# A change to a kernel

A Trainium2 kernel in Tile for eight cores. Each change is traced through the code before it is run; then its result is given, and at the end why.

## The inputs

From the reference program:

~~~python
kernel_name = 'mk_xattn_seq_d2_seqx_r4_8bc5f0'
~~~

The reference program's inputs, by name, type and shape, before any split over the cores:

~~~text
x: bfloat16 [16, 112, 256]
ctx_768: bfloat16 [16, 375, 192]
L0_xattn_ln1_g: bfloat16 [4, 256]
L0_xattn_ln1_b: bfloat16 [4, 256]
L0_xattn_w_qkv: bfloat16 [4, 256, 3072]
L0_xattn_w_sa_o: bfloat16 [4, 1024, 256]
L0_xattn_b_sa_o: bfloat16 [4, 256]
L0_xattn_ln2_g: bfloat16 [4, 256]
L0_xattn_ln2_b: bfloat16 [4, 256]
L0_xattn_w_q: bfloat16 [4, 256, 1024]
L0_xattn_w_kv: bfloat16 [4, 192, 2048]
L0_xattn_w_ca_o: bfloat16 [4, 1024, 256]
L0_xattn_b_ca_o: bfloat16 [4, 256]
L0_xattn_ln3_g: bfloat16 [4, 256]
L0_xattn_ln3_b: bfloat16 [4, 256]
L0_xattn_w_ff1: bfloat16 [4, 256, 1024]
L0_xattn_b_ff1: bfloat16 [4, 1024]
L0_xattn_w_ff2: bfloat16 [4, 1024, 256]
L0_xattn_b_ff2: bfloat16 [4, 256]
L1_xattn_W_proj: bfloat16 [192, 256]
L1_xattn_b_proj: bfloat16 [256]
L1_xattn_g_state: bfloat16 [256]
L1_xattn_beta_state: bfloat16 [256]
L1_xattn_g_input: bfloat16 [256]
L1_xattn_beta_input: bfloat16 [256]
L1_xattn_g_out: bfloat16 [256]
L1_xattn_beta_out: bfloat16 [256]
L1_xattn_W_u: bfloat16 [512, 256]
L1_xattn_b_u: bfloat16 [256]
L1_xattn_W_r: bfloat16 [512, 256]
L1_xattn_b_r: bfloat16 [256]
L1_xattn_W_n: bfloat16 [512, 256]
L1_xattn_b_n: bfloat16 [256]
~~~

## The kernel

This version passes the check below.

~~~python
import concourse.bass as bass
from concourse import mybir
from concourse.masks import make_identity
F = mybir.dt.float32
B = mybir.dt.bfloat16
AF = mybir.ActivationFunctionType
ALU = mybir.AluOpType
DEPTH, NB, N, S, D, CT, H, DH, MLP = 4, 2, 112, 375, 256, 192, 16, 64, 1024
INNER = H * DH
CH = 125
PADQ = 16
EPS = 1e-5
HP, LP = 60, -200
RLO, RHI = 1e-15, 1e15
def input_shard_spec():
    m = ("core_a", "core_b", "hbm")
    return {"x": (m, None, None), "ctx_768": (m, None, None)}
class Rot:
    def __init__(self, tiles):
        self.t, self.i = tiles, -1
    def next(self):
        self.i += 1
        return self.t[self.i % len(self.t)]
def kernel(tc, ins, outs):
    nc = tc.nc
    out = outs[0]
    L0 = lambda k: ins["L0_xattn_" + k]
    L1 = lambda k: ins["L1_xattn_" + k]
    kp = tc.sbuf_pool(name="keep", bufs=1)
    with kp as kp:
        K = {}
        with tc.sbuf_pool(name="const", bufs=1) as cp, tc.sbuf_pool(name="wp", bufs=1) as wp, \
                tc.sbuf_pool(name="wk", bufs=2) as wk, tc.psum_pool(name="ps", bufs=1) as pp:
            fast(tc, ins, L0, L1, K, kp, cp, wp, wk, pp)
        bad = nc.values_load(K["flag"][0:1, 0:1])
        with tc.If(bad != 0, preferred_fallthrough_block=False):
            with tc.sbuf_pool(name="sw", bufs=1) as wp, tc.sbuf_pool(name="sk", bufs=2) as wk, \
                    tc.psum_pool(name="sps", bufs=2) as pp:
                slow(tc, ins, L0, L1, K, wp, wk, pp)
        res, every = K["res"], K["every"]
        with tc.collective(replica_groups=[list(range(8))], shared_outs=[every[:]], sems=1) as cc:
            (recv,) = cc.sems
            cc.remote_dma_broadcast_einops(every[:], res[:].rearrange("p b d -> p (b d)"), remote_sem=recv, repeat="R p f -> S p R f")
            cc.wait_inc(recv, 16, acquire=[every[:]])
        nc.sync.dma_start(out=out.rearrange("(r b) n d -> n r b d", b=NB), in_=every[:].rearrange("p r (b d) -> p r b d", b=NB))
def fast(tc, ins, L0, L1, K, kp, cp, wp, wk, pp):
        nc = tc.nc
        def s_t():
            return pp.tile([128, 512], F, name="sc", tag="sc", bufs=3)
        def mm_t():
            return pp.tile([128, 512], F, name="ch", tag="ch", bufs=3)
        def f_t():
            return pp.tile([128, 512], F, name="fl", tag="fl", bufs=2)
        def o_t(shape, dt=F):
            return pp.tile(shape, dt, name="ch", tag="ch", bufs=3)
        ident = K["ident"] = kp.tile([128, 128], B, name="ident")
        make_identity(nc, ident[:])
        warm = kp.tile([1, 1], F, name="warm")
        nc.vector.memset(warm[:], 0.0)
        nc.scalar.activation(warm[:], warm[:], AF.Exp)
        mhalf = K["mhalf"] = kp.tile([128, 1], F, name="mhalf")
        nc.gpsimd.memset(mhalf[:], -0.5)
        xr0 = K["xr0"] = kp.tile([N, NB, D], B, name="xr0")
        cx = cp.tile([CH, NB, 3, CT], B, name="cx")
        nc.sync.dma_start(out=xr0[:], in_=ins["x"].rearrange("b n d -> n b d"))
        nc.sync.dma_start(out=cx[:, 0], in_=ins["ctx_768"][0].rearrange("(c p) d -> p c d", p=CH))
        lnp = [("ln1_g", 8), ("ln1_b", 8)]
        rest = [("ln2_g", 8), ("ln2_b", 8), ("ln3_g", 8), ("ln3_b", 8), ("b_ff1", 32), ("b_proj", 2), ("g_state", 2),
                ("beta_state", 2), ("g_input", 2), ("beta_input", 2), ("b_r", 2)]
        pidx = {}
        def load_rows(ks, name):
            n = sum(c for _, c in ks)
            prow = cp.tile([n, 128], B, name="prow" + name)
            pt = kp.tile([128, n], F, name="par" + name)
            r = 0
            for k, c in ks:
                src = L0(k).rearrange("l (k p) -> (l k) p", p=128) if c >= 8 else L1(k).rearrange("(k p) -> k p", p=128)
                nc.sync.dma_start(out=prow[r:r + c, :], in_=src)
                pidx[k] = (pt, r)
                r += c
            return prow, pt, n
        def turn_rows(prow, pt, n):
            tp = o_t([128, 128], B)
            nc.tensor.transpose(tp[:, 0:n], prow[:], ident[0:n, 0:n])
            nc.vector.tensor_copy(pt[:], tp[:, 0:n])
        def pcol(k, i, n=1):
            t, r = pidx[k]
            return t[:, r + i:r + i + n]
        K["pcol"] = pcol
        rowsA = load_rows(lnp, "a")
        KK = {"sa_o": 8, "q": 2, "ca_o": 8, "ff1": 2, "ff2": 8}
        W = {}
        def load_qkv(l):
            W["qkv", l] = w = wp.tile([128, 2, 3 * INNER], B, name="w_qkv", bufs=2)
            src = L0("w_qkv")[l].rearrange("(k p) n -> p k n", p=128)
            for j in range(3):
                nc.sync.dma_start(out=w[:, :, j * INNER:(j + 1) * INNER], in_=src[:, :, j * INNER:(j + 1) * INNER])
        def load_kv(l):
            W["kv", l] = wkv[l % 2]
            src = L0("w_kv")[l]
            nc.sync.dma_start(out=wkv[l % 2][:, 0, :], in_=src[0:128, :])
            nc.sync.dma_start(out=wkv[l % 2][0:64, 1, :], in_=src[128:192, :])
        def load_w(nm, l):
            w = L0("w_" + nm)[l]
            W[nm, l] = wp.tile([128, KK[nm], w.shape[1]], B, name="w_" + nm)
            nc.sync.dma_start(out=W[nm, l][:], in_=w.rearrange("(k p) n -> p k n", p=128))
        used = {}
        def after(nm, l):
            used[nm, l] = used.get((nm, l), 0) + 1
            if used[nm, l] == NB and l + 1 < DEPTH:
                load_w(nm, l + 1)
        wkv = [cp.tile([128, 2, 2 * INNER], B, name=f"wkv{i}") for i in range(2)]
        nc.vector.memset(wkv[0][64:128, 1, :], 0.0)
        for hf in range(2):
            cs = slice(hf * INNER, (hf + 1) * INNER)
            nc.sync.dma_start(out=wkv[0][:, 0, cs], in_=L0("w_kv")[0][0:128, cs])
            nc.sync.dma_start(out=wkv[0][0:64, 1, cs], in_=L0("w_kv")[0][128:192, cs])
            if hf == 0:
                load_qkv(0)
        W["kv", 0] = wkv[0]
        nc.sync.dma_start(out=cx[:, 1], in_=ins["ctx_768"][1].rearrange("(c p) d -> p c d", p=CH))
        bias3 = K["bias3"] = {}
        bias1 = K["bias1"] = {}
        def load_bias3(k):
            bias3[k] = kp.tile([N, DEPTH * D], B, name="bc_" + k)
            nc.sync.dma_start(out=bias3[k][:], in_=L0(k).rearrange("l d -> (l d)").partition_broadcast(N))
        load_w("sa_o", 0)
        load_bias3("b_sa_o")
        rowsB = load_rows(rest, "b")
        load_w("q", 0)
        load_w("ca_o", 0)
        load_bias3("b_ca_o")
        load_w("ff1", 0)
        load_w("ff2", 0)
        load_bias3("b_ff2")
        load_qkv(1)
        nc.vector.memset(wkv[1][64:128, 1, :], 0.0)
        load_kv(1)
        for k in ("g_out", "beta_out", "b_proj"):
            bias1[k] = kp.tile([128, D], B, name="bc1_" + k)
            nc.sync.dma_start(out=bias1[k][:], in_=L1(k)[:].partition_broadcast(128))
        turn_rows(*rowsA)
        xs = []
        for b in range(NB):
            x = wk.tile([N, D], F, name=f"x{b}", tag=f"x{b}", bufs=2)
            nc.vector.tensor_copy(x[:], xr0[:, b])
            xs.append(x)
        ctxT = K["ctxT"] = kp.tile([128, 2, 768], B, name="ctxT")
        nc.vector.memset(ctxT[64:128, 1, :], 0.0)
        for b in range(NB):
            nc.vector.memset(ctxT[:, :, b * 384 + S:(b + 1) * 384], 0.0)
        def ctx_T(b):
            for c in range(3):
                t0 = b * 384 + c * CH
                tp = o_t([128, 256], B)
                nc.tensor.transpose(tp[:, 0:CH], cx[:, b, c, 0:128], ident[0:CH, 0:CH])
                nc.tensor.transpose(tp[0:64, 128:128 + CH], cx[:, b, c, 128:192], ident[0:CH, 0:CH])
                nc.vector.tensor_copy(ctxT[:, 0, t0:t0 + CH], tp[:, 0:CH])
                nc.scalar.copy(ctxT[0:64, 1, t0:t0 + CH], tp[0:64, 128:128 + CH])
        def rot(n, shape, name, dt=B, pad=None, ones=None, eng=nc.gpsimd):
            ts = []
            for i in range(n):
                t = cp.tile(shape, dt, name=f"{name}{i}")
                if pad is not None:
                    eng.memset(t[(slice(None),) + pad], 0.0)
                if ones is not None:
                    nc.gpsimd.memset(t[(slice(None),) + ones], 1.0)
                ts.append(t)
            return Rot(ts)
        hTs = [rot(3, [128, 2 * N + PADQ], f"hT{b}", pad=(slice(2 * N, None),)) for b in range(NB)]
        aTs = [rot(2, [128, 8 * N + PADQ], f"aT{b}", pad=(slice(8 * N, None),)) for b in range(NB)]
        qbs = [Rot([cp.tile([128, 16 * N], B, name=f"qb{b}{i}") for i in range(2)]) for b in range(NB)]
        for b in range(NB):
            nc.vector.memset(qbs[b].t[0][:], 0.0)
            for i in range(8):
                nc.gpsimd.memset(qbs[b].t[1][:, i * 2 * N:(i + 1) * 2 * N], 0.0)
        ks_ = [rot(1, [128, 8 * N + PADQ], f"ks{b}", pad=(slice(8 * N, None),)) for b in range(NB)]
        vss = [rot(1, [N, H, DH + 1], f"vs{b}", ones=(slice(None), slice(DH, None))) for b in range(NB)]
        e1s = [rot(3, [N, 4 * N + PADQ], f"e1{b}", pad=(slice(4 * N, None),)) for b in range(NB)]
        e2s = [rot(3, [CH, 12 * N + PADQ], f"e2{b}", pad=(slice(12 * N, None),)) for b in range(NB)]
        kTs = [cp.tile([128, 8, 384], B, name=f"kT{b}") for b in range(NB)]
        vcs = [cp.tile([CH, 3, H, DH + 1], B, name=f"vc{b}") for b in range(NB)]
        ctx_T(0)
        for b in range(NB):
            nc.gpsimd.memset(kTs[b][:, :, S:384], 0.0)
            nc.gpsimd.memset(vcs[b][:, :, :, DH:DH + 1], 1.0)
        def ln_stats(x):
            st = wk.tile([N, 6], F, name="st", bufs=4)
            mv = wk.tile([N, 2], F, name="mv", bufs=4)
            rs = wk.tile([N, 1], F, name="rs", bufs=4)
            nc.vector.bn_stats(st[:], x)
            nc.vector.bn_aggr(mv[:], st[:])
            nc.vector.tensor_scalar_add(mv[:, 1:2], mv[:, 1:2], EPS)
            nc.gpsimd.tensor_tensor(rs[:], mv[:, 1:2], mhalf[0:N], op=ALU.pow)
            return mv, rs
        def ln_T(b, x, g, bt, l):
            with tc.high_priority(offset=HP):
                mv, rs = ln_stats(x[:])
                xn = wk.tile([N, D], B, name="xn", bufs=4)
                nc.vector.tensor_scalar(xn[:], x[:], mv[:, 0:1], rs[:], op0=ALU.subtract, op1=ALU.mult)
                return t_affine(b, xn, g, bt, l)
        def t_affine(b, xn, g, bt, l):
            hT = hTs[b].next()
            tp = o_t([128, 2, N], B)
            for k in range(2):
                nc.tensor.transpose(tp[:, k], xn[:, k * 128:(k + 1) * 128], ident[0:N, 0:N])
            for k in range(2):
                nc.vector.tensor_scalar(hT[:, k * N:(k + 1) * N], tp[:, k], pcol(g, 2 * l + k), pcol(bt, 2 * l + k),
                                        op0=ALU.mult, op1=ALU.add)
            return hT
        def ev(eng, o, i):
            if eng == "v":
                nc.vector.tensor_copy(o, i)
            else:
                nc.scalar.copy(o, i)
        def proj_T(w, hT, dst, engs, c0=0, bd=False):
            for g in range(2):
                ps = mm_t()
                for j in range(4):
                    m = g * 4 + j
                    for k in range(2):
                        nc.tensor.matmul(ps[:, j * N:(j + 1) * N], w[:, k, c0 + m * 128:c0 + (m + 1) * 128],
                                         hT[:, k * N:(k + 1) * N], start=k == 0, stop=k == 1)
                if bd:
                    d4 = dst[:, g * 8 * N:(g + 1) * 8 * N].rearrange("p (a i n) -> p a i n", i=2, n=N)
                    p3 = ps[:, 0:4 * N].rearrange("p (a n) -> p a n", n=N)
                    ev("v", d4[0:64, :, 0], p3[0:64])
                    ev("a", d4[64:128, :, 1], p3[64:128])
                else:
                    ev(engs[g % len(engs)], dst[:, g * 4 * N:(g + 1) * 4 * N], ps[:, 0:4 * N])
                yield 0.46
        def norm_group(O, attn, j, b, i):
            rc = rall[:, b, i * H + j * 4:i * H + j * 4 + 4]
            nc.vector.reciprocal(rc, O[0:N, :, DH])
            nc.vector.tensor_tensor(attn[:, j * 256:(j + 1) * 256].rearrange("p (h d) -> p h d", d=DH),
                                    O[0:N, :, 0:DH], rc.unsqueeze(2).to_broadcast([N, 4, DH]), op=ALU.mult)
        def attn_T(attn, aT, g, eng):
            tp = o_t([128, 4, N], B)
            for j in range(4):
                c = (g * 4 + j) * 128
                nc.tensor.transpose(tp[:, j], attn[:, c:c + 128], ident[0:N, 0:N])
            ev(eng, aT[:, g * 4 * N:(g + 1) * 4 * N].rearrange("p (a n) -> p a n", n=N), tp[:])
        def self_attn(b, q, kk, vs, aT, i):
            attn = wk.tile([N, INNER], B, name=f"attn{b}", bufs=2)
            for j in range(4):
                ps = s_t()
                e = e1s[b].next()
                for pl in range(2):
                    p = j * 2 + pl
                    nc.tensor.matmul(ps[:, pl * 2 * N:(pl + 1) * 2 * N], kk[:, p * N:p * N + 128],
                                     q[:, p * 2 * N:(p + 1) * 2 * N], start=True, stop=True)
                nc.scalar.activation(e[:, 0:4 * N], ps[0:N, 0:4 * N], AF.Exp, scale=0.125)
                O = o_t([128, 4, DH + 1])
                for hh in range(4):
                    nc.tensor.matmul(O[:, hh], e[:, hh * N:hh * N + 128], vs[:, j * 4 + hh], start=True, stop=True)
                norm_group(O, attn, j, b, i)
                yield 0.37
                if j % 2:
                    attn_T(attn, aT, j // 2, "a")
                    yield 0.23
        def cross_attn(b, q, kT, vc, aT, i):
            attn = wk.tile([N, INNER], B, name=f"attn{b}", bufs=2)
            for j in range(4):
                e = e2s[b].next()
                for u in range(3):
                    ps = s_t()
                    for v in range(2):
                        pl, c = (u * 2 + v) // 3, (u * 2 + v) % 3
                        p = j * 2 + pl
                        nc.tensor.matmul(ps[:, v * 2 * N:(v + 1) * 2 * N], kT[:, p, c * CH:c * CH + 128],
                                         q[:, p * 2 * N:(p + 1) * 2 * N], start=True, stop=True)
                    nc.scalar.activation(e[:, u * 4 * N:(u + 1) * 4 * N], ps[0:CH, 0:4 * N], AF.Exp, scale=0.125)
                    yield 0.23
                O = o_t([128, 4, DH + 1])
                for hh in range(4):
                    for c in range(3):
                        cc = (((hh // 2) * 3 + c) * 2 + hh % 2) * N
                        nc.tensor.matmul(O[:, hh], e[:, cc:cc + 128], vc[:, c, j * 4 + hh], start=c == 0, stop=c == 2)
                norm_group(O, attn, j, b, i)
                yield 0.4
                if j % 2:
                    attn_T(attn, aT, j // 2, "v")
                    yield 0.23
        def out_proj(aT, w, xb, b, xh=None):
            ps = mm_t()
            for k in range(8):
                nc.tensor.matmul(ps[:, 0:D], aT[:, k * N:k * N + 128], w[:, k], start=k == 0, stop=k == 7)
            if xh is not None:
                nc.vector.tensor_tensor(xh[:], ps[0:N, 0:D], xb[:], op=ALU.add)
            x = wk.tile([N, D], F, name=f"x{b}", tag=f"x{b}", bufs=2)
            nc.vector.tensor_tensor(x[:], ps[0:N, 0:D], xb[:], op=ALU.add)
            return x
        def add_bias(x, k, l):
            xb = wk.tile([N, D], F, name="xb", bufs=3)
            nc.gpsimd.tensor_tensor(xb[:], x[:], bias3[k][:, l * D:(l + 1) * D], op=ALU.add)
            return xb
        def kv_proj(l, b, w):
            kT, vc = kTs[b], vcs[b]
            for m in range(8):
                ps = f_t()
                for k in range(2):
                    nc.tensor.matmul(ps[:, 0:S], w[:, k, m * 128:(m + 1) * 128], ctxT[:, k, b * 384:b * 384 + S],
                                     start=k == 0, stop=k == 1)
                ev("a", kT[:, m, 0:S], ps[:, 0:S])
            for c in range(3):
                for hf in range(2):
                    ps = f_t()
                    for k in range(2):
                        t0 = b * 384 + c * CH
                        nc.tensor.matmul(ps[:], ctxT[:, k, t0:t0 + 128], w[:, k, INNER + hf * 512:INNER + (hf + 1) * 512],
                                         start=k == 0, stop=k == 1)
                    ev("v", vc[:, c, hf * 8:(hf + 1) * 8, 0:DH], ps[0:CH].rearrange("p (h d) -> p h d", d=DH))
        W1 = {}
        hb = cp.tile([128, 2], F, name="hb")
        def load_w1():
            for k in ("W_proj", "W_u", "W_r", "W_n"):
                kk = 2 if k == "W_proj" else 4
                W1[k] = cp.tile([128, kk, D], B, name="w1_" + k)
                if k == "W_proj":
                    nc.gpsimd.memset(W1[k][:], 0.0)
                    nc.sync.dma_start(out=W1[k][:, 0], in_=L1(k)[0:128])
                    nc.sync.dma_start(out=W1[k][0:64, 1], in_=L1(k)[128:192])
                else:
                    nc.sync.dma_start(out=W1[k][:], in_=L1(k).rearrange("(k p) n -> p k n", p=128))
            for i, k in enumerate(("b_u", "b_n")):
                nc.sync.dma_start(out=brow[0:1, i], in_=L1(k)[:].partition_broadcast(1))
            nc.vector.tensor_scalar_mul(hb[:], pcol("b_r", 0, 2), 0.5)
        def chain(b):
            x = xs[b]
            for l in range(DEPTH):
                if b == 0:
                    if 0 < l < DEPTH - 1:
                        load_qkv(l + 1)
                    if l == DEPTH - 2:
                        load_w1()
                w = W["qkv", l]
                hT = ln_T(b, x, "ln1_g", "ln1_b", l)
                xb = add_bias(x, "b_sa_o", l)
                if l == 0:
                    with tc.high_priority(offset=LP // 4):
                        kv_proj(l, b, W["kv", l])
                    if b:
                        load_kv(2)
                yield 0.11
                q, kb, vs = qbs[b].next(), ks_[b].next(), vss[b].next()
                yield from proj_T(w, hT, q, "", bd=True)
                yield from proj_T(w, hT, kb, "av", c0=INNER)
                for hf in range(2):
                    ps = mm_t()
                    for k in range(2):
                        nc.tensor.matmul(ps[:], hT[:, k * N:k * N + 128], w[:, k, 2 * INNER + hf * 512:2 * INNER + (hf + 1) * 512],
                                         start=k == 0, stop=k == 1)
                    ev("v", vs[:, hf * 8:(hf + 1) * 8, 0:DH], ps[0:N].rearrange("p (h d) -> p h d", d=DH))
                    yield 0.53
                aT = aTs[b].next()
                if l == 0 and b == 0:
                    ctx_T(1)
                    turn_rows(*rowsB)
                yield from self_attn(b, q, kb, vs, aT, 2 * l)
                x = out_proj(aT, W["sa_o", l], xb, b)
                after("sa_o", l)
                yield 1.05
                hT = ln_T(b, x, "ln2_g", "ln2_b", l)
                xb = add_bias(x, "b_ca_o", l)
                yield 0.11
                q = qbs[b].next()
                yield from proj_T(W["q", l], hT, q, "", bd=True)
                after("q", l)
                aT = aTs[b].next()
                yield from cross_attn(b, q, kTs[b], vcs[b], aT, 2 * l + 1)
                x = out_proj(aT, W["ca_o", l], xb, b)
                after("ca_o", l)
                yield 1.05
                if l + 1 == DEPTH:
                    with tc.high_priority(offset=LP):
                        tok_proj(b)
                if l + 1 < DEPTH:
                    with tc.high_priority(offset=LP):
                        kv_proj(l + 1, b, W["kv", l + 1])
                    if b == NB - 1 and l + 3 < DEPTH:
                        load_kv(l + 3)
                hT = ln_T(b, x, "ln3_g", "ln3_b", l)
                xb = add_bias(x, "b_ff2", l)
                yield 0.11
                gT = aTs[b].next()
                for g in range(2):
                    ps = mm_t()
                    for j in range(4):
                        m = g * 4 + j
                        for k in range(2):
                            nc.tensor.matmul(ps[:, j * N:(j + 1) * N], W["ff1", l][:, k, m * 128:(m + 1) * 128],
                                             hT[:, k * N:(k + 1) * N], start=k == 0, stop=k == 1)
                    for j in range(4):
                        m = g * 4 + j
                        nc.scalar.activation(gT[:, m * N:(m + 1) * N], ps[:, j * N:(j + 1) * N], AF.Gelu,
                                             bias=pcol("b_ff1", l * 8 + m))
                after("ff1", l)
                yield 0.94
                xh = wk.tile([N, D], B, name="xh") if l == DEPTH - 1 else None
                x = out_proj(gT, W["ff2", l], xb, b, xh)
                after("ff2", l)
                yield 1.05
            yield from final(b, x, xh)
        res = K["res"] = kp.tile([N, NB, D], B, name="res")
        K["every"] = kp.tile([N, 8, NB * D], B, name="every")
        NR = DEPTH * 2 * H + 1
        rall = cp.tile([N, NB, NR], F, name="rall")
        ones = cp.tile([N, 1], B, name="ones")
        nc.vector.memset(ones[:], 1.0)
        tok = [cp.tile([CH, 3, D + 1], B, name=f"tok{b}") for b in range(NB)]
        tokT = [cp.tile([128, 2, 384], B, name=f"tokT{b}") for b in range(NB)]
        orow = cp.tile([128, 128], B, name="orow")
        brow = cp.tile([128, 2, D], B, name="brow")
        def tok_proj(b):
            for m in range(2):
                ps = f_t()
                for k in range(2):
                    nc.tensor.matmul(ps[:, 0:S], W1["W_proj"][:, k, m * 128:(m + 1) * 128], ctxT[:, k, b * 384:b * 384 + S],
                                     start=k == 0, stop=k == 1)
                nc.vector.tensor_scalar_add(tokT[b][:, m, 0:S], ps[:, 0:S], pcol("b_proj", m))
            for c in range(3):
                ps = f_t()
                t0 = b * 384 + c * CH
                for k in range(2):
                    nc.tensor.matmul(ps[:, 0:D], ctxT[:, k, t0:t0 + 128], W1["W_proj"][:, k, :], start=k == 0, stop=k == 1)
                nc.vector.tensor_tensor(tok[b][:, c, 0:D], ps[0:CH, 0:D], bias1["b_proj"][0:CH], op=ALU.add)
        def final(b, x, xh):
            tp = o_t([128, 2, N], B)
            for k in range(2):
                nc.tensor.transpose(tp[:, k], xh[:, k * 128:(k + 1) * 128], ident[0:N, 0:N])
            xT = wk.tile([128, 2, N], B, name="xT")
            nc.vector.tensor_copy(xT[:], tp[:])
            ps = s_t()
            for c in range(3):
                for k in range(2):
                    nc.tensor.matmul(ps[:, c * N:(c + 1) * N], tokT[b][:, k, c * CH:c * CH + 128], xT[:, k],
                                     start=k == 0, stop=k == 1)
            e = e2s[b].next()
            nc.scalar.activation(e[:, 0:3 * N], ps[0:CH, 0:3 * N], AF.Exp, scale=1.0 / 16.0)
            O = o_t([128, D + 1])
            for c in range(3):
                nc.tensor.matmul(O[:], e[:, c * N:c * N + 128], tok[b][:, c], start=c == 0, stop=c == 2)
            psT = ln_T(b, x, "g_state", "beta_state", 0)
            psh = wk.tile([128, 2 * N], B, name="psh")
            nc.gpsimd.tensor_scalar(psh[:], psT[:, 0:2 * N], 0.5, None, op0=ALU.mult)
            pr, pu, pn = (f_t(), s_t()), f_t(), s_t()
            st = wk.tile([N, 6], F, name="st", bufs=4)
            mv = wk.tile([N, 2], F, name="mv", bufs=4)
            rs = wk.tile([N, 1], F, name="rs", bufs=4)
            ee = wk.tile([N, 1], F, name="ee")
            xn = wk.tile([N, D], B, name="xn", bufs=4)
            rc = rall[:, b, NR - 1:NR]
            with tc.high_priority(offset=HP):
                nc.vector.tensor_copy(rc, O[0:N, D:D + 1])
                nc.vector.bn_stats(st[:], O[0:N, 0:D])
                nc.gpsimd.tensor_scalar(ee[:], rc, rc, EPS, op0=ALU.mult, op1=ALU.mult)
                nc.vector.bn_aggr(mv[:], st[:])
                nc.vector.tensor_tensor(mv[:, 1:2], mv[:, 1:2], ee[:], op=ALU.add)
                nc.gpsimd.tensor_tensor(rs[:], mv[:, 1:2], mhalf[0:N], op=ALU.pow)
                nc.vector.tensor_scalar(xn[:], O[0:N, 0:D], mv[:, 0:1], rs[:], op0=ALU.subtract, op1=ALU.mult)
            for m in range(2):
                for k in range(2):
                    nc.tensor.matmul(pr[m][:, 0:N], W1["W_r"][:, k, m * 128:(m + 1) * 128],
                                     psT[:, k * N:(k + 1) * N], start=k == 0, stop=False)
            nc.tensor.matmul(pu[:, 0:D], orow[:], brow[:, 0], start=True, stop=False)
            for k in range(2):
                nc.tensor.matmul(pu[:, 0:D], psT[:, k * N:k * N + 128], W1["W_u"][:, k], start=False, stop=False)
            nc.tensor.matmul(pn[:, 0:D], orow[:], brow[:, 1], start=True, stop=False)
            inT = t_affine(b, xn, "g_input", "beta_input", 0)
            for m in range(2):
                for k in range(2):
                    nc.tensor.matmul(pr[m][:, 0:N], W1["W_r"][:, 2 + k, m * 128:(m + 1) * 128],
                                     inT[:, k * N:(k + 1) * N], start=False, stop=k == 1)
            for k in range(2):
                nc.tensor.matmul(pu[:, 0:D], inT[:, k * N:k * N + 128], W1["W_u"][:, 2 + k], start=False, stop=k == 1)
            for k in range(2):
                nc.tensor.matmul(pn[:, 0:D], inT[:, k * N:k * N + 128], W1["W_n"][:, 2 + k], start=False, stop=False)
            rr = wk.tile([128, 2 * N], F, name="rr")
            rp = hTs[b].next()
            for m in range(2):
                ms = slice(m * N, (m + 1) * N)
                nc.scalar.activation(rr[:, ms], pr[m][:, 0:N], AF.Tanh, bias=hb[:, m:m + 1], scale=0.5)
                nc.vector.scalar_tensor_tensor(rp[:, ms], rr[:, ms], 1.0, psh[:, ms], op0=ALU.add, op1=ALU.mult)
            for k in range(2):
                nc.tensor.matmul(pn[:, 0:D], rp[:, k * N:k * N + 128], W1["W_n"][:, k], start=False, stop=k == 1)
            zu = wk.tile([N, D], F, name="zu")
            nc.scalar.activation(zu[:], pu[0:N, 0:D], AF.Tanh, scale=0.5)
            nc.vector.tensor_scalar(zu[:], zu[:], 0.5, 0.5, op0=ALU.mult, op1=ALU.add)
            ax = wk.tile([N, D], F, name="ax")
            nc.vector.tensor_tensor(ax[:], zu[:], x[:], op=ALU.mult)
            nc.vector.tensor_tensor(ax[:], x[:], ax[:], op=ALU.subtract)
            zn = wk.tile([N, D], F, name="zn")
            with tc.high_priority(offset=HP):
                nc.scalar.activation(zn[:], pn[0:N, 0:D], AF.Tanh)
                nc.vector.tensor_tensor(zn[:], zu[:], zn[:], op=ALU.mult)
                nc.vector.tensor_tensor(zn[:], zn[:], ax[:], op=ALU.add)
                mv, rs = ln_stats(zn[:])
                nc.vector.scalar_tensor_tensor(zn[:], zn[:], mv[:, 0:1], bias1["g_out"][0:N], op0=ALU.subtract, op1=ALU.mult)
                nc.vector.scalar_tensor_tensor(res[:, b], zn[:], rs[:], bias1["beta_out"][0:N], op0=ALU.mult, op1=ALU.add)
            yield 1.0
        nc.gpsimd.memset(orow[:], 0.0)
        nc.gpsimd.memset(orow[0:1], 1.0)
        nc.gpsimd.memset(brow[:], 0.0)
        for b in range(NB):
            nc.gpsimd.memset(tokT[b][:, :, S:384], 0.0)
            nc.gpsimd.memset(tok[b][:, :, D:D + 1], 1.0)
        gens = [chain(b) for b in range(NB)]
        vt = [0.0, 7.0]
        live = [0, 1]
        while live:
            b = min(live, key=lambda i: vt[i])
            try:
                vt[b] += next(gens[b])
            except StopIteration:
                live.remove(b)
        ok = wk.tile([N, NB * NR], F, name="ok")
        rf = rall[:].rearrange("p b r -> p (b r)")
        nc.vector.scalar_tensor_tensor(ok[:], rf, RLO, rf, op0=ALU.max, op1=ALU.is_equal)
        nc.vector.scalar_tensor_tensor(ok[:], rf, RHI, ok[:], op0=ALU.is_le, op1=ALU.mult)
        okr = wk.tile([N, 1], B, name="okr")
        nc.vector.tensor_reduce(okr[:], ok[:], axis=mybir.AxisListType.X, op=ALU.min)
        pf = o_t([128, 8])
        nc.tensor.matmul(pf[0:1, 0:1], okr[:], ones[:], start=True, stop=True)
        flag = K["flag"] = kp.tile([1, 1], mybir.dt.int32, name="flag")
        nc.vector.tensor_scalar(flag[:], pf[0:1, 0:1], N - 0.5, None, op0=ALU.is_lt)
def slow(tc, ins, L0, L1, K, wp, wk, pp):
    nc = tc.nc
    ident, pcol, ctxT, bias3, bias1 = (K[k] for k in ("ident", "pcol", "ctxT", "bias3", "bias1"))
    AX = mybir.AxisListType.X
    def ps():
        return pp.tile([128, 512], F, name="pm", tag="pm")
    def transp(dst, src, n, m):
        t = pp.tile([128, 128], B, name="pt", tag="pt")
        nc.tensor.transpose(t[0:m, 0:n], src, ident[0:n, 0:n])
        nc.vector.tensor_copy(dst, t[0:m, 0:n])
    def load(w, kk, name):
        t = wp.tile([128, kk, w.shape[1]], B, name=name)
        if w.shape[0] % 128:
            nc.vector.memset(t[64:128, kk - 1, :], 0.0)
            for k in range(kk):
                r = min(128, w.shape[0] - k * 128)
                nc.sync.dma_start(out=t[0:r, k], in_=w[k * 128:k * 128 + r])
        else:
            nc.sync.dma_start(out=t[:], in_=w.rearrange("(k p) n -> p k n", p=128))
        return t
    def ln(x, dst):
        st = wk.tile([N, 6], F, name="st")
        mv = wk.tile([N, 2], F, name="mv")
        rs = wk.tile([N, 1], F, name="rs")
        nc.vector.bn_stats(st[:], x)
        nc.vector.bn_aggr(mv[:], st[:])
        nc.vector.tensor_scalar_add(mv[:, 1:2], mv[:, 1:2], EPS)
        nc.gpsimd.tensor_tensor(rs[:], mv[:, 1:2], K["mhalf"][0:N], op=ALU.pow)
        nc.vector.tensor_scalar(dst, x, mv[:, 0:1], rs[:], op0=ALU.subtract, op1=ALU.mult)
    def ln_T(x, g, bt, l, name):
        xn = wk.tile([N, D], B, name="xn")
        ln(x, xn[:])
        hT = wk.tile([128, 2, N], B, name=name)
        for k in range(2):
            transp(hT[:, k], xn[:, k * 128:(k + 1) * 128], N, 128)
            nc.vector.tensor_scalar(hT[:, k], hT[:, k], pcol(g, 2 * l + k), pcol(bt, 2 * l + k), op0=ALU.mult, op1=ALU.add)
        return hT
    def mm(dst, lhs, rhs, kk):
        for k in range(kk):
            nc.tensor.matmul(dst, lhs(k), rhs(k), start=k == 0, stop=k == kk - 1)
    def soft(s, nk, scale, vfun, dst, nd):
        mx = wk.tile([N, 1], F, name="mx")
        sm = wk.tile([N, 1], F, name="sm")
        e = wk.tile([N, 384], B, name="e")
        nc.vector.tensor_reduce(mx[:], s, axis=AX, op=ALU.max)
        nc.vector.tensor_scalar_mul(mx[:], mx[:], -scale)
        nc.scalar.activation(e[:, 0:nk], s, AF.Exp, bias=mx[:], scale=scale, accum_out=sm[:])
        nc.vector.reciprocal(sm[:], sm[:])
        ch = CH if nk == S else nk
        eT = wk.tile([128, 3, N], B, name="eT")
        O = ps()
        for c in range(nk // ch):
            transp(eT[0:ch, c], e[:, c * ch:(c + 1) * ch], N, ch)
        mm(O[0:N, 0:nd], lambda c: eT[0:ch, c], vfun, nk // ch)
        nc.vector.tensor_scalar_mul(dst, O[0:N, 0:nd], sm[:])
    def attn_out(qT, kT, nk, v, w, x, bias):
        a = wk.tile([N, INNER], B, name="a")
        for h in range(H):
            o, p = (h % 2) * 64, h // 2
            s = ps()
            nc.tensor.matmul(s[0:N, 0:nk], qT[o:o + 64, p], kT[o:o + 64, p, 0:nk], start=True, stop=True)
            soft(s[0:N, 0:nk], nk, 0.125, lambda c: v[:, c, h * DH:(h + 1) * DH], a[:, h * DH:(h + 1) * DH], DH)
        aT = wk.tile([128, 8, N], B, name="aT")
        for k in range(8):
            transp(aT[:, k], a[:, k * 128:(k + 1) * 128], N, 128)
        return resid(aT, w, x, bias)
    def resid(aT, w, x, bias):
        o = ps()
        mm(o[0:N, 0:D], lambda k: aT[:, k], lambda k: w[:, k], 8)
        y = wk.tile([N, D], F, name="x", bufs=3)
        nc.vector.tensor_tensor(y[:], o[0:N, 0:D], x[:], op=ALU.add)
        nc.vector.tensor_tensor(y[:], y[:], bias, op=ALU.add)
        return y
    def proj_T(w, hT, c0, name):
        t = wk.tile([128, 8, N], B, name=name)
        for m in range(8):
            o = ps()
            mm(o[:, 0:N], lambda k: w[:, k, c0 + m * 128:c0 + (m + 1) * 128], lambda k: hT[:, k], 2)
            nc.vector.tensor_copy(t[:, m], o[:, 0:N])
        return t
    xs = []
    for b in range(NB):
        x = wk.tile([N, D], F, name="x", bufs=3)
        nc.vector.tensor_copy(x[:], K["xr0"][:, b])
        xs.append(x)
    for l in range(DEPTH):
        bl = lambda k: bias3[k][:, l * D:(l + 1) * D]
        wqkv = load(L0("w_qkv")[l], 2, "wqkv")
        wkv = load(L0("w_kv")[l], 2, "wkv")
        wl = {k: load(L0("w_" + k)[l], kk, "w" + k) for k, kk in (("sa_o", 8), ("q", 2), ("ca_o", 8), ("ff1", 2), ("ff2", 8))}
        for b in range(NB):
            x, t0 = xs[b], b * 384
            hT = ln_T(x[:], "ln1_g", "ln1_b", l, "hT")
            qT = proj_T(wqkv, hT, 0, "qT")
            kT = proj_T(wqkv, hT, INNER, "kT")
            v = wk.tile([N, 1, INNER], B, name="v")
            for hf in range(2):
                o = ps()
                c0 = 2 * INNER + hf * 512
                mm(o[0:N], lambda k: hT[:, k], lambda k: wqkv[:, k, c0:c0 + 512], 2)
                nc.vector.tensor_copy(v[:, 0, hf * 512:(hf + 1) * 512], o[0:N])
            x = attn_out(qT, kT, N, v, wl["sa_o"], x, bl("b_sa_o"))
            hT = ln_T(x[:], "ln2_g", "ln2_b", l, "hT")
            qT = proj_T(wl["q"], hT, 0, "qT")
            kc = wk.tile([128, 8, S], B, name="kc", bufs=1)
            vc = wk.tile([CH, 3, INNER], B, name="vc", bufs=1)
            for m in range(8):
                o = ps()
                mm(o[:, 0:S], lambda k: wkv[:, k, m * 128:(m + 1) * 128], lambda k: ctxT[:, k, t0:t0 + S], 2)
                nc.vector.tensor_copy(kc[:, m], o[:, 0:S])
            for c in range(3):
                for hf in range(2):
                    o = ps()
                    c0 = INNER + hf * 512
                    mm(o[0:CH], lambda k: ctxT[:, k, t0 + c * CH:t0 + (c + 1) * CH], lambda k: wkv[:, k, c0:c0 + 512], 2)
                    nc.vector.tensor_copy(vc[:, c, hf * 512:(hf + 1) * 512], o[0:CH])
            x = attn_out(qT, kc, S, vc, wl["ca_o"], x, bl("b_ca_o"))
            hT = ln_T(x[:], "ln3_g", "ln3_b", l, "hT")
            gT = wk.tile([128, 8, N], B, name="gT")
            for m in range(8):
                o = ps()
                mm(o[:, 0:N], lambda k: wl["ff1"][:, k, m * 128:(m + 1) * 128], lambda k: hT[:, k], 2)
                nc.scalar.activation(gT[:, m], o[:, 0:N], AF.Gelu, bias=pcol("b_ff1", l * 8 + m))
            xs[b] = resid(gT, wl["ff2"], x, bl("b_ff2"))
    for k in ("b_u", "b_n"):
        bias1[k] = wp.tile([128, D], B, name="s_" + k)
        nc.sync.dma_start(out=bias1[k][:], in_=L1(k)[:].partition_broadcast(128))
    w1 = {k: load(L1(k), kk, "w1" + k) for k, kk in (("W_proj", 2), ("W_u", 4), ("W_r", 4), ("W_n", 4))}
    for b in range(NB):
        x, t0 = xs[b], b * 384
        tokT = wk.tile([128, 2, S], B, name="tokT")
        tok = wk.tile([CH, 3, D], B, name="tok")
        for m in range(2):
            o = ps()
            mm(o[:, 0:S], lambda k: w1["W_proj"][:, k, m * 128:(m + 1) * 128], lambda k: ctxT[:, k, t0:t0 + S], 2)
            nc.vector.tensor_scalar_add(tokT[:, m], o[:, 0:S], pcol("b_proj", m))
        for c in range(3):
            o = ps()
            mm(o[0:CH, 0:D], lambda k: ctxT[:, k, t0 + c * CH:t0 + (c + 1) * CH], lambda k: w1["W_proj"][:, k], 2)
            nc.vector.tensor_tensor(tok[:, c], o[0:CH, 0:D], bias1["b_proj"][0:CH], op=ALU.add)
        xh = wk.tile([N, D], B, name="xh")
        nc.vector.tensor_copy(xh[:], x[:])
        xT = wk.tile([128, 2, N], B, name="xT")
        for k in range(2):
            transp(xT[:, k], xh[:, k * 128:(k + 1) * 128], N, 128)
        s = ps()
        mm(s[0:N, 0:S], lambda k: xT[:, k], lambda k: tokT[:, k], 2)
        rt = wk.tile([N, D], F, name="rt")
        soft(s[0:N, 0:S], S, 1.0 / 16.0, lambda c: tok[:, c], rt[:], D)
        psT = ln_T(x[:], "g_state", "beta_state", 0, "psT")
        inT = ln_T(rt[:], "g_input", "beta_input", 0, "inT")
        cat = lambda k: (psT if k < 2 else inT)[:, k % 2]
        rp = wk.tile([128, 2, N], B, name="rp")
        hb = wk.tile([128, 2], F, name="hb")
        nc.vector.tensor_scalar_mul(hb[:], pcol("b_r", 0, 2), 0.5)
        for m in range(2):
            o = ps()
            mm(o[:, 0:N], lambda k: w1["W_r"][:, k, m * 128:(m + 1) * 128], cat, 4)
            r = wk.tile([128, N], F, name="r")
            nc.scalar.activation(r[:], o[:, 0:N], AF.Tanh, bias=hb[:, m:m + 1], scale=0.5)
            nc.vector.tensor_scalar(r[:], r[:], 0.5, 0.5, op0=ALU.mult, op1=ALU.add)
            nc.vector.tensor_tensor(rp[:, m], r[:], psT[:, m], op=ALU.mult)
        u = wk.tile([N, D], F, name="u")
        o = ps()
        mm(o[0:N, 0:D], cat, lambda k: w1["W_u"][:, k], 4)
        nc.vector.tensor_tensor(u[:], o[0:N, 0:D], bias1["b_u"][0:N], op=ALU.add)
        nc.scalar.activation(u[:], u[:], AF.Tanh, scale=0.5)
        z = wk.tile([N, D], F, name="z")
        o = ps()
        mm(o[0:N, 0:D], lambda k: (rp if k < 2 else inT)[:, k % 2], lambda k: w1["W_n"][:, k], 4)
        nc.vector.tensor_tensor(z[:], o[0:N, 0:D], bias1["b_n"][0:N], op=ALU.add)
        nc.scalar.activation(z[:], z[:], AF.Tanh)
        nc.vector.tensor_tensor(z[:], z[:], x[:], op=ALU.subtract)
        nc.vector.scalar_tensor_tensor(z[:], u[:], 1.0, z[:], op0=ALU.add, op1=ALU.mult)
        nc.vector.scalar_tensor_tensor(z[:], z[:], 0.5, x[:], op0=ALU.mult, op1=ALU.add)
        ln(z[:], z[:])
        nc.vector.tensor_tensor(z[:], z[:], bias1["g_out"][0:N], op=ALU.mult)
        nc.vector.tensor_tensor(K["res"][:, b], z[:], bias1["beta_out"][0:N], op=ALU.add)
~~~

## The check

Each version is built for the chip and then run in the instruction-level simulator with its race detector on. The run must end, and the outputs must be finite and agree with the reference within bounds. A version can fail by a data race, a semaphore race, a deadlock, NaN or inf, wrong values, a read of memory that it has not written, or a refusal by the build. The simulator fills memory that was never written with NaN and refuses most reads of bytes that still belong to an earlier tile. Tile gives a tile its slot at its first write; tiles of one tag take their slots in the order in which the code first writes them, while other ready work may be reordered; a deadlock over slots is found when the kernel is built.

## Change 1, to the kernel above

~~~diff
--- before.py
+++ after.py
@@ -505,7 +505,7 @@
             nc.gpsimd.memset(tokT[b][:, :, S:384], 0.0)
             nc.gpsimd.memset(tok[b][:, :, D:D + 1], 1.0)
         gens = [chain(b) for b in range(NB)]
-        vt = [0.0, 7.0]
+        vt = [0.0, 2.0]
         live = [0, 1]
         while live:
             b = min(live, key=lambda i: vt[i])
~~~

### Trace

1. The diff has one hunk. `vt = [0.0, 7.0]` becomes `vt = [0.0, 2.0]`. It alters no tile, tag, shape or semaphore directly. It alters the order in which the bodies of `chain(0)` and `chain(1)` are written out, and so touches what the two generators share, among it `ctxT`, `wkv`, the `w_qkv` slots, the single `w_*` slots counted by `after`, the PSUM tags `sc`, `ch`, `fl`, and the parameter columns filled by `turn_rows(*rowsB)`.

2. How the loop picks: `b = min(live, key=lambda i: vt[i])`, then `vt[b] += next(gens[b])`. Chain 0 runs until its clock passes 2.0. First trip: LN1, `add_bias`, `kv_proj(0, 0, ...)`, `yield 0.11`, giving 0.11. The q `proj_T` yields 0.46 twice: 0.57, 1.03. The k `proj_T` yields 0.46 twice: 1.49, 1.95. At 1.95 chain 0 is still the smaller. The next trip writes V half 0 and yields 0.53, giving 2.48. Now 2.0 < 2.48, so chain 1 starts here.

3. What chain 0 has not yet written at 2.48: V half 1 (yield to 3.01), and after it the block `if l == 0 and b == 0: ctx_T(1); turn_rows(*rowsB)`. That block runs only when chain 0 is resumed from 3.01.

4. What chain 1 does on its first trip: `ln_T(1, x, "ln1_g", "ln1_b", 0)` needs the columns of `rowsA`, and `turn_rows(*rowsA)` ran before the generators. `add_bias` reads `bias3["b_sa_o"]`, loaded earlier. Both close. Then `if l == 0:` calls `kv_proj(0, 1, W["kv", 0])`.

5. Does `kv_proj` for b = 1 find its input written? Its matmuls read `ctxT[:, k, b * 384:b * 384 + S]`, columns 384 to 758, and then the blocks at `t0 = 384, 509, 634`, each 128 wide. Writers of `ctxT` so far are the memset of `ctxT[64:128, 1, :]`, the memsets of columns 375..383 and 759..767, and `ctx_T(0)`, which fills columns 0..374. For k = 0, columns 384..758 have no writer on any partition. For k = 1, partitions 0..63 have none. The only writer is `ctx_T(1)`, which by step 3 comes later in program order.

6. Could scheduling rescue it? `tc.high_priority(offset=LP // 4)` changes priority only. Dependences are tracked from access history in the traced order, so a later write becomes a write after the read and must wait for the reads. The reads therefore come before `nc.vector.tensor_copy(ctxT[:, 0, t0:t0 + CH], ...)` on every schedule. The tile is a single `kp` tile whose slot was taken at the memset, so no slot wait stops the read either. TensorE reads never-written bytes.

7. The old offset for comparison: with 7.0, chain 0 passes 3.01 and executes the block before chain 1 starts, so `ctx_T(1)` preceded the reads. The constant was carrying that ordering.

8. Are the weight rotations affected? `load_kv(2)` rewrites `wkv[0]` after both `kv_proj` calls of layer 0 in the text, which is sound. `load_qkv(2)` comes at chain 0's l = 1, later than chain 1's layer 0 QKV reads, and the shorter lag makes that rotation easier. `after(nm, l)` reloads at the second use, independent of which chain is second. `w_kv` for layer 1 sits in `wkv[1]`, loaded up front; `load_kv(3)` runs in chain 1 after both layer 1 K/V projections, as chain 0 is ahead.

9. `turn_rows(*rowsB)`: after its first trip chain 1 stands at 2.11, and gets to 2.57 before chain 0 resumes from 2.48. Its first `ln2_g` use follows many yields totalling several units, beyond chain 0's 3.01, so that read finds its columns. Only the context columns are read too early.

10. Weighing: the single certain fault is step 5, a read of `ctxT` columns 384..758 before any instruction writes them. It occurs in layer 0, ahead of any value comparison. The bytes would hold the NaN fill, so NaN would be the follow-on symptom in K and V of batch 1, but the first fault is the unwritten read itself. The forecast is a failure by reading memory never written.

Verdict before the run: it reads memory that it has not written, or goes out of bounds (chance of passing: 3 in 100).

### Result

The version read memory that it had not written, or went out of bounds.

~~~text
concourse.bass_interp.WorkerFailure: Worker process crashed during simulation: 1 (exit code 1), 2 (exit code 1), 3 (exit code 1), 4 (exit code 1), 5 (exit code 1), 6 (exit code 1), 7 (exit code 1), 8 (exit code 1)
Worker 1 raised RuntimeError: Attempt to read data for sbuf tensor ctxT_188 (id: 32) accessed memory that's uninitialized
(The other workers' errors are in this exception's `raised`, and on stderr.)
~~~

## Trying a fix

Step 5 already found this fault: the message's uninitialized sbuf tensor `ctxT_188` is the `ctxT` whose columns 384 to 758 `kv_proj(0, 1, ...)` reads before `ctx_T(1)` is written out. All eight workers crash. Chain 1 has to call `ctx_T` before its own projection.

~~~diff
--- before.py
+++ after.py
@@ -338,4 +338,6 @@
                 xb = add_bias(x, "b_sa_o", l)
                 if l == 0:
+                    if b:
+                        ctx_T(b)
                     with tc.high_priority(offset=LP // 4):
                         kv_proj(l, b, W["kv", l])
@@ -355,5 +357,4 @@
                 aT = aTs[b].next()
                 if l == 0 and b == 0:
-                    ctx_T(1)
                     turn_rows(*rowsB)
                 yield from self_attn(b, q, kb, vs, aT, 2 * l)
~~~

`ctx_T(1)` now precedes its reader in chain 1's own text, whatever `vt` holds. It takes `ch` tiles between yields, where no other tile is still unread, so no slot cycle appears. No space is added. `turn_rows(*rowsB)` still runs from 3.01, well before any `ln2_g` use. The weight reloads keep their order at the shorter lag. The remaining risk is a hidden ordering elsewhere. Chance of passing: 90 in 100.

The patched version passed the check.

The pass confirms that the offset of 2.0 works once `ctx_T(b)` stands ahead of chain 1's `kv_proj`; the patched version was not run on a chip. The patch cures the fault and keeps the change whole. "Chain 1 has to call `ctx_T`" is too strong: a `ctx_T(1)` before the generators start would also precede the reads. "No other tile is still unread" holds only of the `ch` tiles: chain 1's `hT` and `xb` are written and still unread where it calls `ctx_T(b)`. `turn_rows(*rowsB)` still stands in chain 0, but chain 1 first reads its columns 6.00 after its own start, so any offset of 0 or more keeps it ahead of that read.

## Why change 1 failed

Tile takes dependences from the traced order of accesses to a tile, so a read written out before its writer runs before it, whatever the priorities. Here the writer stood in one generator and the reader in the other, and only the clocks ordered them. The 7.0 in `vt` protected the read, because chain 0 passed 3.01 before chain 1 began.

A chip would be harmed too: the code makes batch 1's layer 0 keys and values from whatever SBUF held. That is not run.

The trace in hindsight. The forecast was right. Step 5 decided it, by listing every writer of `ctxT` before chain 1's first `kv_proj`. Step 3 had placed the missing writer after 3.01, and step 6 rightly refused to let priority move it forward. The first result settles that the unwritten read is met before any NaN. Steps 8 and 9 cleared the weight rotations and the `rowsB` columns by argument; the patched version keeps the offset of 2.0 and passes, which bears them out at that offset.

To carry over. When a change alters the starting offset between interleaved generators, recompute which trip each has reached, and check that any shared tile filled inside one generator is written out before the other's first read.
